# A change to a kernel

A Trainium2 kernel in raw Bass. Each change is traced through the code before it is run; then its result is given, and at the end why.

## The inputs

From the reference program:

~~~python
kernel_name = 'mk_xattn_ffn_d4_seqx_r8_8037a9'
~~~

The reference program's inputs, by name, type and shape:

~~~text
x: float32 [32, 56, 128]
ctx_768: float32 [32, 1500, 96]
mask_BxS2_bf1: bool [32, 1500]
L0_xattn_Wq: float32 [128, 128]
L0_xattn_bq: float32 [128]
L0_xattn_Wkv: float32 [256, 96]
L0_xattn_bkv: float32 [256]
L0_xattn_Wo: float32 [128, 128]
L0_xattn_bo: float32 [128]
L0_ffn_gate_w: float32 [9, 128]
L0_ffn_dyn_gate_w: float32 [8, 64, 128]
L0_ffn_dyn_up_w: float32 [8, 64, 128]
L0_ffn_dyn_down_w: float32 [8, 128, 64]
L0_ffn_sh_gate_w: float32 [1, 256, 128]
L0_ffn_sh_up_w: float32 [1, 256, 128]
L0_ffn_sh_down_w: float32 [1, 128, 256]
L1_xattn_Wq: float32 [128, 1024]
L1_xattn_Wk: float32 [96, 1024]
L1_xattn_Wv: float32 [96, 1024]
L1_xattn_Wo: float32 [1024, 128]
L1_xattn_bo: float32 [128]
L1_ffn_router_w: float32 [4, 128, 4]
L1_ffn_router_b: float32 [4, 4]
L1_ffn_ln_g: float32 [4, 4, 128]
L1_ffn_ln_b: float32 [4, 4, 128]
L1_ffn_w1: float32 [4, 4, 128, 512]
L1_ffn_b1: float32 [4, 4, 512]
L1_ffn_w2: float32 [4, 4, 512, 128]
L1_ffn_b2: float32 [4, 4, 128]
L2_xattn_Wq: float32 [128, 128]
L2_xattn_Wk: float32 [96, 128]
L2_xattn_Wv: float32 [96, 128]
L2_xattn_Wo: float32 [128, 128]
L2_ffn_Wg: float32 [8, 128]
L2_ffn_W1: float32 [8, 256, 128]
L2_ffn_W2: float32 [8, 256, 128]
L2_ffn_W3: float32 [8, 128, 256]
L3_xattn_Wq: float32 [128, 128]
L3_xattn_bq: float32 [128]
L3_xattn_Wk: float32 [96, 128]
L3_xattn_bk: float32 [128]
L3_xattn_Wv: float32 [96, 128]
L3_xattn_bv: float32 [128]
L3_ffn_weight: float32 [128, 128]
L3_ffn_bias: float32 [128]
~~~

## The kernel

This version passes the check below. Parts that the changes do not touch are left out, as marked.

~~~python
from contextlib import ExitStack
import concourse.bass as bass
from concourse import mybir
F32 = mybir.dt.float32
F32R = mybir.dt.float32r
U8 = mybir.dt.uint8
U32 = mybir.dt.uint32
ALU = mybir.AluOpType
ACT = mybir.ActivationFunctionType
AX = mybir.AxisListType
P = 128
D = 128
B, L = 32, 56
S, C = 1500, 96
T = B * L
NT = T // P
KT, NK = 12, 125
BANKS, BK = 3, 500
GT = KT // BANKS
CR = C + 2
CO = C + 1
PAIR = 2 * L
NP = B // 2
TC = 448
# ... lines 25 to 27 left out
HEADS = 16
# ... lines 29 to 31 left out
class Stage:
    def __init__(self, nc, ctx, name):
        self.nc, self.ctx, self.name, self.sems = nc, ctx, name, []
# ... lines 35 to 39 left out
    def sb(self, name, shape, dt=F32):
        return self.ctx.enter_context(self.nc.sbuf_tensor(f"{self.name}_{name}", shape, dt))
    def ps(self, name, shape):
        return self.ctx.enter_context(self.nc.psum_tensor(f"{self.name}_{name}", shape, F32))
    def sem(self, name):
        self.sems.append(self.nc.alloc_semaphore(f"{self.name}_{name}"))
        return self.sems[-1]
# ... lines 47 to 53 left out
def constants(nc, g):
    with ExitStack() as ctx:
        st = Stage(nc, ctx, "const")
        cleared, dved = st.sem("cleared"), st.sem("dve")
        block = ctx.enter_context(nc.Block())
        @block.vector
        def _(dve):
            link = chain(dve, dved)
            link(dve.memset(g.ones[:], 1.0))
            link(dve.memset(g.zeros[:], 0.0))
            link(dve.memset(g.xnt[:, T:T + 2 * PAIR], 0.0))
            link(dve.memset(g.half[:], -0.5))
        @block.gpsimd
        def _(pool):
# ... lines 68 to 81 left out
            def band(tile, cols, width, n):
# ... lines 83 to 85 left out
                pool.affine_select(out=tile, in_=tile, compare_op=ALU.is_ge, fill=0.0, base=width - 1,
                                   pattern=[[width, cols]], channel_multiplier=-1).then_inc(cleared, 1)
            band(g.hm8[:], 16, 8, 10)
            band(g.hm64[:], 2, 64, 12)
            for tile, cols, width in picks:
                v = tile[:].rearrange("e (c w) -> e c w", w=width)
                pool.affine_select(out=v, in_=v, compare_op=ALU.is_equal, fill=0.0, base=0,
                                   pattern=[[-1, cols], [0, width]], channel_multiplier=1).then_inc(cleared, 1)
# ... lines 94 to 98 left out
def context_prep(nc, g, ctx_d, mask_d, ctx_t):
    with ExitStack() as ctx:
        st = Stage(nc, ctx, "cprep")
# ... lines 102 to 104 left out
        ps = [st.ps(f"ps{n}", [P, 512]) for n in range(6)]
        loaded = [st.sem(f"loaded{n}") for n in range(2)]
        stored = [st.sem(f"stored{n}") for n in range(2)]
        mask_in, mask_done, mask_out = st.sem("mask_in"), st.sem("mask_done"), st.sem("mask_out")
        turned, kept, ones = st.sem("turned"), st.sem("kept"), st.sem("ones")
        block = ctx.enter_context(nc.Block())
        ctx_v = ctx_d.rearrange("b (p t) c -> p b (t c)", t=KT)
        @block.sync
        def _(sp):
# ... lines 114 to 117 left out
            sp.dma_start(ctx_t[:, C + 1, :], maskf[:]).then_inc(mask_out, 16)
            with sp.Fori(1, NP) as i:
                for h in range(2):
                    sp.wait_ge(turned, 6 * i - 3 + 3 * h - 0)
# ... lines 122 to 126 left out
        def _(pe):
            def pair(i, first):
                for h in range(2):
                    pe.wait_ge(loaded[h], 16 * (i + 1))
                    for k in range(BANKS):
# ... lines 132 to 136 left out
                        m.then_inc(turned, 1)
# ... lines 138 to 141 left out
        def _(dve):
# ... lines 143 to 149 left out
            def pair(i, first):
                for h in range(2):
                    for k in range(BANKS):
                        dve.wait_ge(turned, 6 * i + 3 * h + k + 1)
                        if not first and k == 0:
                            dve.wait_ge(stored[h], 16 * i)
                        dve.tensor_copy(tr[0:C, h, k * BK:(k + 1) * BK], ps[3 * h + k][0:C, 0:BK]).then_inc(kept, 1)
# ... lines 157 to 160 left out
        def _(act):
            act.wait_ge(ones, 1)
            with act.Fori(0, NP) as i:
                for h in range(2):
                    act.wait_ge(kept, 6 * i + 3 * h + 3)
                    act.dma_start(ctx_t[bass.ds(2 * i + h, 1), 0:CO, :].rearrange("o r s -> (o r) s"), tr[:, h, :]
                                  ).then_inc(stored[h], 16)
            for h in range(2):
                act.wait_ge(stored[h], 16 * NP)
def renorm(nc, g, name, base, addt=None, scale=None, raw_t=None, norm=True):
    with ExitStack() as ctx:
        st = Stage(nc, ctx, name)
# ... lines 173 to 176 left out
        turned, based, raw_turned, dved = st.sem("turned"), st.sem("based"), st.sem("raw_turned"), st.sem("dved")
        raw_kept, powed, back, varred, normed = (st.sem(x) for x in ("raw_kept", "powed", "back", "varred", "normed"))
        kept = st.sem("kept")
        groups = [(n, 4 * n, min(4 * n + 4, NT)) for n in range(4)]
        block = ctx.enter_context(nc.Block())
# ... lines 182 to 184 left out
        def _(pe):
            for n, a, b in groups if addt is not None else ():
                for t in range(a, b):
                    m = pe.transpose(psa[n][:, t - a, :], addt[:, t * P:(t + 1) * P], g.ident[:])
                m.then_inc(turned, 1)
            for n, a, b in groups if raw_t is not None else ():
                if addt is not None:
                    pe.wait_ge(based, n + 1)
                for t in range(a, b):
                    m = pe.transpose(psb[n][:, t - a, :], base[:, t, :], g.ident[:])
                m.then_inc(raw_turned, 1)
            for n, a, b in groups if norm else ():
                pe.wait_ge(normed, n + 1)
                if raw_t is not None:
                    pe.wait_ge(raw_kept, n + 1)
                for t in range(a, b):
                    m = pe.transpose(psb[n][:, t - a, :], g.xn[:, t, :], g.ident[:])
                m.then_inc(back, 1)
        @block.vector
        def _(dve):
            link = chain(dve, dved)
            for n, a, b in groups:
                v = base[:, a:b, :]
                if scale is not None:
                    link(dve.tensor_tensor(v, v, bc(scale, a, b), ALU.mult))
                if addt is not None:
                    dve.wait_ge(turned, n + 1)
                    dve.tensor_tensor(v, v, psa[n][:, 0:b - a, :], ALU.add).then_inc(based, 1)
                    dve.wait_ge(based, n + 1)
                if norm:
                    link(dve.tensor_reduce(mu[:, a:b], v, AX.X, ALU.add))
                    link(dve.tensor_scalar(mu[:, a:b], mu[:, a:b], 1.0 / D, None, ALU.mult))
                    link(dve.tensor_tensor(xc[:, a:b, :], v, bc(mu, a, b), ALU.subtract))
                    link(dve.tensor_tensor(sq[:, a:b, :], xc[:, a:b, :], xc[:, a:b, :], ALU.mult))
                    link(dve.tensor_reduce(var[:, a:b], sq[:, a:b, :], AX.X, ALU.add))
                    dve.tensor_scalar(var[:, a:b], var[:, a:b], 1.0 / D, EPS, ALU.mult, ALU.add).then_inc(varred, 1)
            for n, a, b in groups if norm else ():
                dve.wait_ge(powed, n + 1)
                dve.tensor_tensor(g.xn[:, a:b, :], xc[:, a:b, :], bc(rstd, a, b), ALU.mult).then_inc(normed, 1)
        @block.gpsimd
        def _(pool):
            for n, a, b in groups if norm else ():
                pool.wait_ge(varred, n + 1)
                pool.tensor_tensor(rstd[:, a:b], var[:, a:b], g.half[:, a:b], ALU.pow).then_inc(powed, 1)
        @block.scalar
        def _(act):
            for n, a, b in groups if raw_t is not None else ():
                act.wait_ge(raw_turned, n + 1)
                act.activation(raw_t[:, a * P:b * P].rearrange("p (t c) -> p t c", c=P), psb[n][:, 0:b - a, :],
                               ACT.Copy).then_inc(raw_kept, 1)
            for n, a, b in groups if norm else ():
# ... lines 236 to 247 stand in the diff
            st = Stage(nc, ctx, name + "w")
            buf = {n: st.sb(n, shape) for n, shape, _ in loads}
# ... lines 250 to 256 stand in the diff
            moves = [(tile[n], f, src) for n, _, ls in loads for f, src in ls]
            moves += [(tile[n], f, src) for n, f, src in masked["direct"]]
            jobs = [(lambda s=s: s(tile), None, w, n, lambda d=d: d(tile), 1.0) for s, w, n, d in turns]
            nturn = len(jobs)
            hg = min(hc, 5 if hc < 5 else 4)
            for k in range(kc):
                for h0 in range(0, hc, hg):
                    a, b = k * hc + h0, k * hc + h0 + hg
                    jobs.append((lambda k=k: tile["wq"][:, k, :], lambda a=a, b=b: wkm[:, a:b, :], D, hg * CR,
                                 lambda a=a, b=b: a_w[:, a:b, :], scale))
            if q_bias:
# ... lines 268 to 274 stand in the diff
            block = ctx.enter_context(nc.Block())
            @block.sync
            def _(sp):
                sp.wait_ge(cleared, len(clears))
                for t, f, src in moves:
                    with nc.allow_non_contiguous_dma(reason="biases as columns"):
                        sp.dma_start(f(t), src).then_inc(loaded, 16)
                sp.wait_ge(loaded, 16 * len(moves))
            @block.tensor
            def _(pe):
                pe.wait_ge(loaded, 16 * len(moves))
                for n, (lhs, rhs, rows, cols, _, _) in enumerate(jobs):
                    if n >= 8:
                        pe.wait_ge(kept, n - 7)
                    if n == nturn:
                        pe.wait_ge(mixed, 1 if vo_direct else 2)
                    if rhs is None:
                        src = lhs()
                        k = src.shape[0]
                        m = pe.transpose(ps[n % 8][0:rows, 0:cols], src, g.ident[0:k, 0:k])
                    else:
                        m = pe.matmul(ps[n % 8][0:rows, 0:cols], lhs(), rhs(), start=True, stop=True)
                    m.then_inc(made, 1)
            @block.vector
            def _(dve):
                for n, (t, v) in enumerate(clears):
                    dve.memset(t, v).then_inc(cleared, 1)
                    dve.wait_ge(cleared, n + 1)
                if heads == HEADS:
                    hm = g.hm8 if kc == 1 else g.hm64
                for n, (_, _, rows, cols, dst, sc) in enumerate(jobs):
                    if n == nturn:
                        dve.wait_ge(kept, nturn) if nturn else None
                        dve.wait_ge(loaded, 16 * len(moves))
# ... lines 309 to 314 stand in the diff
                                ins = dve.tensor_copy(d4, s4)
                            else:
                                m4 = hm[:, 0:hc].rearrange("p (k h c) -> p k h c", k=1, c=1)
                                ins = dve.tensor_tensor(d4, s4.broadcast_to([P, kc, hc, w]),
                                                        m4.broadcast_to([P, kc, hc, w]), ALU.mult)
                            ins.then_inc(mixed, 1)
                    dve.wait_ge(made, n + 1)
                    out, src = dst(), ps[n % 8][0:rows, 0:cols]
# ... lines 323 to 328 stand in the diff
        slots = 2 * gp
        nu = 2 * HEADS * L // P if full else gp
        total = nu * ng
        tg = gp * PAIR
        hq = min(heads, TC // PAIR)
        nq = heads // hq
        width = heads * L if full else P // 2
        with ExitStack() as ctx:
            st = Stage(nc, ctx, name + "m")
            raw = st.sb("raw", [CR, slots, S])
            cxt = st.sb("cxt", [CR, slots, 2, S], F32R)
            cn = st.sb("cn", [NK, slots, KT, CO])
            q32 = st.sb("q32", [CR, TC])
            qhi, qlo = (st.sb(n, [CR, slots, width if full else P], F32R) for n in ("qhi", "qlo"))
            prob = st.sb("prob", [P, 2, S])
            prob_t = st.sb("prob_t", [NK, 2, KT, P])
            bank_max, neg_max = st.sb("bank_max", [P, 2, BANKS]), st.sb("neg_max", [P, 2])
            den, on = st.sb("den", [P, 2]), st.sb("on", [P, 2, CO])
            on_t = st.sb("on_t", [CO, slots, width])
            ps_s = st.ps("ps_s", [P, BANKS, 512])
            ps_t = [st.ps(f"ps_t{n}", [P, 512]) for n in range(2)]
            ps_o, ps_r, ps_q = st.ps("ps_o", [P, 512]), st.ps("ps_r", [P, 512]), st.ps("ps_q", [P, 512])
            ctx_in = [st.sem(f"ctx_in{h}") for h in range(slots)]
            ctxt_in = [st.sem(f"ctxt_in{h}") for h in range(slots)]
            high_made = [st.sem(f"high_made{h}") for h in range(slots)]
            low_made = [st.sem(f"low_made{h}") for h in range(slots)]
            (ones_set, scored, bank_maxed, maxed, exped, turned, kept_dve, kept_act, summed, denned, normed,
             o_turned, o_kept, q_made, q_added, q_kept, projected, out_kept) = (st.sem(x) for x in (
                 "ones_set", "scored", "bank_maxed", "maxed", "exped", "turned", "kept_dve", "kept_act", "summed",
                 "denned", "normed", "o_turned", "o_kept", "q_made", "q_added", "q_kept", "projected", "out_kept"))
            ctx_v = ctx_d.rearrange("b (p t) c -> p b t c", t=KT)
            block = ctx.enter_context(nc.Block())
            def sequences(u):
                u %= nu
                return [u * slots // nu] if full else [2 * u, 2 * u + 1]
            def first_of(u):
                return not full or u % nu % (nu // 2) == 0
            def used(h):
                return (h + 1) * nu // 2 if full else h // 2 + 1
            peel = -(-4 // nu)
            behind = 1 + 3 // nu
            def steps(eng, step):
                for i in range(peel):
# ... lines 372 to 381 left out
            def live(i, u, lag):
                return not isinstance(i, int) or 0 <= nu * i + u - lag < total
            def later(i, u, lag):
                return not isinstance(i, int) or nu * i + u - lag > 0
            def low_part(eng, i, h):
                eng.wait_ge(high_made[h], i + 1)
                eng.tensor_tensor(cxt[:, h, 1, :], raw[:, h, :], cxt[:, h, 0, :].bitcast(F32), ALU.subtract
                                  ).then_inc(low_made[h], 1)
            @block.sync
            def _(sp):
                sp.wait_ge(ones_set, 3)
                def load_turned(i, first):
                    for h in range(slots):
                        if not first:
                            sp.wait_ge(low_made[h], i)
                        sp.dma_start(raw[:, h, :], ctx_t[bass.ds(slots * i + h, 1), :, :].rearrange("o r s -> (o r) s")
                                     ).then_inc(ctxt_in[h], 16)
                def load(i, first):
                    for h in range(slots):
                        if not first:
                            sp.wait_ge(summed, nu * i - nu + used(h))
                        sp.dma_start(cn[:, h, :, 0:C],
                                     ctx_v[:, bass.ds(slots * i + h, 1), :, :].rearrange("p o t c -> p (o t) c")
                                     ).then_inc(ctx_in[h], 16)
# ... lines 406 to 412 left out
                for h in range(slots):
                    sp.wait_ge(ctx_in[h], 16 * ng)
                    sp.wait_ge(ctxt_in[h], 16 * ng)
            @block.gpsimd
            def _(pool):
                def split(i, first):
                    for h in range(slots):
                        if full:
                            pool.wait_ge(ctxt_in[h], 16 * (i + 1))
                            if not first:
                                pool.wait_ge(scored, BANKS * (nu * i - nu + used(h)))
                            pool.tensor_tensor(cxt[:, h, 0, :], raw[:, h, :],
                                               g.zeros[0:CR, 0:1].broadcast_to([CR, S]), ALU.add).then_inc(high_made[h], 1)
# ... lines 426 to 431 left out
            def _(pe):
                def queries(i, q):
                    n = nq * i + q
                    if not isinstance(n, int) or n > 0:
                        pe.wait_ge(q_kept, n)
                    if q == 0 and (not isinstance(i, int) or i > behind):
                        pe.wait_ge(out_kept, i - behind)
# ... lines 439 to 441 left out
                    m.then_inc(q_made, 1)
                def scores(i, u):
                    v = nu * i + u
                    for h in sequences(u) if first_of(u) else ():
                        pe.wait_ge(low_made[h], i + 1)
                    if u == 0:
                        pe.wait_ge(q_kept, nq * (i + 1))
                    for k in range(BANKS):
                        if later(i, u, 0):
                            pe.wait_ge(exped, BANKS * (v - 1) + k + 1)
                        keys = slice(k * BK, (k + 1) * BK)
                        for h in sequences(u):
                            at = (slice(u * P - h * width, (u + 1) * P - h * width)) if full else slice(0, P)
# ... lines 455 to 458 left out
                        m.then_inc(scored, 1)
                def turn(i, u, k):
                    v = nu * i + u
                    pe.wait_ge(exped, BANKS * v + k + 1)
                    if k < 2:
                        if later(i, u, 0):
                            pe.wait_ge(*((kept_dve, 2 * v) if k == 0 else (kept_act, v)))
                    else:
                        pe.wait_ge(kept_dve, 2 * v + 1)
# ... lines 468 to 471 left out
                    m.then_inc(turned, 1)
                def sums(i, u):
                    v = nu * i + u
                    pe.wait_ge(kept_dve, 2 * v + 2)
                    pe.wait_ge(kept_act, v + 1)
                    for h in sequences(u) if first_of(u) else ():
                        pe.wait_ge(ctx_in[h], 16 * (i + 1 + (u // nu)))
# ... lines 479 to 481 left out
                    part = P // len(hs)
                    for n, h in enumerate(hs):
                        at = slice(n * part, (n + 1) * part)
# ... lines 485 to 494 left out
                def project(i):
                    pe.wait_ge(o_kept, nu * (i + 1))
                    n = nq * (i + behind + 1)
                    pe.wait_ge(q_kept, min(n, nq * (ng + 1)) if isinstance(i, int) else n)
                    for h in range(heads):
                        m = pe.matmul(ps_q[:, 0:tg], vo[:, h, :], on_t[:, :, h * L:(h + 1) * L],
                                      start=(h == 0), stop=(h == heads - 1))
                    m.then_inc(projected, 1)
                def step(i, u):
# ... lines 504 to 523 left out
            def _(dve):
                def queries(i):
                    for q in range(nq):
                        n = nq * i + q
                        src = ps_q[0:CR, 0:hq * tg].rearrange("p (h b l) -> p b h l", h=hq, b=slots)
                        mid = q32[:, 0:hq * tg].rearrange("p (b h l) -> p b h l", b=slots, h=hq)
                        bias = cb[:, q * hq:(q + 1) * hq].rearrange("p (b h l) -> p b h l", b=1, l=1)
# ... lines 531 to 533 left out
                        if full:
                            cols = slice(q * hq * L, (q + 1) * hq * L)
# ... lines 536 to 548 left out
                def maxima(i, u):
# ... lines 550 to 558 left out
                def keep(i, u, k):
                    v = nu * i + u
                    dve.wait_ge(turned, BANKS * v + k + 1)
                    if later(i, u, 1):
                        dve.wait_ge(summed, v - 1)
                    dve.tensor_copy(prob_t[:, u % 2, k * GT:(k + 1) * GT, :],
                                    ps_t[(BANKS * u + k) % 2][0:NK, :].rearrange("p (t r) -> p t r", t=GT)
                                    ).then_inc(kept_dve, 1)
# ... lines 567 to 576 left out
                def step(i, u):
# ... lines 578 to 598 left out
            def _(act):
# ... lines 600 to 603 left out
                def exps(i, u):
                    s = u % 2
                    v = nu * i + u
                    act.wait_ge(maxed, v + 1)
                    if later(i, u, 1):
                        act.wait_ge(turned, BANKS * (v - 1))
                    for k in range(BANKS):
                        act.activation(prob[:, s, k * BK:(k + 1) * BK], ps_s[:, k, 0:BK], ACT.Exp,
                                       bias=neg_max[:, s:s + 1]).then_inc(exped, 1)
                def keep(i, u):
                    v = nu * i + u
                    act.wait_ge(turned, BANKS * (v + 1))
                    if later(i, u, 1):
                        act.wait_ge(summed, v - 1)
                    act.activation(prob_t[:, u % 2, 2 * GT:KT, :],
                                   ps_t[(BANKS * u + 2) % 2][0:NK, :].rearrange("p (t r) -> p t r", t=GT),
                                   ACT.Copy).then_inc(kept_act, 1)
                def o_keep(i, u):
# ... lines 622 to 625 left out
                    flat = on_t[:].rearrange("p b c -> p (b c)")
                    act.activation(flat[:, u % nu * P:(u % nu + 1) * P], ps_r[0:CO, 0:P], ACT.Copy
                                   ).then_inc(o_kept, 1)
                def out(i):
                    act.wait_ge(projected, i + 1)
                    act.activation(g.addt[:, bass.ds(i * tg, tg)], ps_q[:, 0:tg], ACT.Identity,
                                   bias=ob[:, 0:1]).then_inc(out_kept, 1)
                def step(i, u):
# ... lines 634 to 655 left out
def logits(nc, g, name, xt, experts, w_dram, b_dram, w_turned, out):
    with ExitStack() as ctx:
        st = Stage(nc, ctx, name)
        raw, w, bias = st.sb("raw", [16, D]), st.sb("w", [D, experts]), st.sb("bias", [1, experts])
        psw, psl = st.ps("psw", [P, 512]), st.ps("psl", [P, NT, experts])
        loaded, turned, kept, made, done = (st.sem(x) for x in ("loaded", "turned", "kept", "made", "done"))
        n_in = 1 + (b_dram is not None)
        block = ctx.enter_context(nc.Block())
        @block.sync
        def _(sp):
            if b_dram is not None:
                sp.dma_start(bias[:], b_dram.rearrange("(o e) -> o e", o=1)).then_inc(loaded, 16)
            sp.dma_start(w[:] if w_turned else raw[0:experts, :], w_dram).then_inc(loaded, 16)
            sp.wait_ge(loaded, 16 * n_in)
# ... lines 670 to 681 left out
        def _(dve):
            if not w_turned:
                dve.wait_ge(turned, 1)
                dve.tensor_copy(w[:], psw[:, 0:experts]).then_inc(kept, 1)
            dve.wait_ge(made, 1)
            dve.tensor_copy(out, psl[:, :, :]).then_inc(done, 1)
def turn_weights(nc, g, name, experts, src, dst):
    with ExitStack() as ctx:
        st = Stage(nc, ctx, name)
        ps = [st.ps(f"ps{n}", [P, 512]) for n in range(4)]
        made, kept = st.sem("made"), st.sem("kept")
        block = ctx.enter_context(nc.Block())
        @block.tensor
        def _(pe):
            for n in range(4):
                for t in range(4 * n, min(4 * n + 4, NT)):
                    m = pe.transpose(ps[n][0:experts, (t % 4) * P:(t % 4 + 1) * P], src[:, t, :], g.ident[:])
                m.then_inc(made, 1)
        @block.vector
        def _(dve):
            for n in range(4):
                a, b = 512 * n, min(512 * n + 512, T)
                dve.wait_ge(made, n + 1)
                dve.tensor_copy(dst[0:experts, a:b], ps[n][0:experts, 0:b - a]).then_inc(kept, 1)
def route_mixer(nc, g, full, gw):
    with ExitStack() as ctx:
        st = Stage(nc, ctx, "mixer")
# ... lines 709 to 715 left out
        ps = st.ps("ps", [P, 512])
        pst = st.ps("pst", [P, 512])
        dved, asked, exped, masked, counted = (st.sem(x) for x in ("dved", "asked", "exped", "masked", "counted"))
        block = ctx.enter_context(nc.Block())
        exps = []
        @block.vector
        def _(dve):
# ... lines 723 to 737 left out
            done = [1 + 2 * NT]
# ... lines 739 to 803 left out
        def _(act):
            for n, tile in enumerate(exps):
                act.wait_ge(asked, n + 1)
                act.activation(tile, tile, ACT.Exp).then_inc(exped, 1)
        @block.tensor
        def _(pe):
            pe.wait_ge(masked, 1)
            m = mask[:].rearrange("p t e -> p (t e)")
            pe.matmul(ps[:, 0:NT * 8], g.tri[:], m, start=True, stop=True)
            pe.matmul(pst[:, 0:NT * 8], g.ones[:], m, start=True, stop=True).then_inc(counted, 1)
def route_top2(nc, g, name, lg, experts, of_probs, w, wsum):
    with ExitStack() as ctx:
        st = Stage(nc, ctx, name)
# ... lines 817 to 820 left out
        dved, asked, exped = st.sem("dved"), st.sem("asked"), st.sem("exped")
        block = ctx.enter_context(nc.Block())
# ... lines 823 to 858 left out
        def _(act):
            act.wait_ge(asked, 1)
            t = v[:, :, 0:experts if of_probs else 2]
            act.activation(t, t, ACT.Exp).then_inc(exped, 1)
def gated_mlp(nc, g, name, packs, up_srcs, down_srcs, pick, experts, gwt):
    with ExitStack() as outer:
        so = Stage(nc, outer, name)
# ... lines 866 to 876 left out
            def _(sp):
                for w, k, n, src in up_srcs:
                    sp.dma_start(raw[w][:, k:k + n, :], src.rearrange("(k p) d -> p k d", p=P)).then_inc(loaded, 16)
                for k, n, src in down_srcs:
                    sp.dma_start(raw[2][:, k * P:(k + n) * P].rearrange("d (e i) -> d e i", e=src.shape[0]),
                                 src.rearrange("e d i -> d e i")).then_inc(loaded, 16)
                sp.wait_ge(loaded, 16 * n_in)
            @block.tensor
            def _(pe):
                pe.wait_ge(loaded, 16 * n_in)
                for n, (src, _) in enumerate(jobs):
                    if n >= 8:
                        pe.wait_ge(kept, n - 7)
                    pe.transpose(ps[n % 8][:, 0:P], src, g.ident[:]).then_inc(made, 1)
            @block.vector
            def _(dve):
                for n, (_, dst) in enumerate(jobs):
                    dve.wait_ge(made, n + 1)
                    dve.tensor_copy(dst, ps[n % 8][:, 0:P]).then_inc(kept, 1)
# ... lines 896 to 964 left out
        st = Stage(nc, ctx, name)
# ... lines 966 to 969 left out
        loaded, scaled, upped, gelued, summed, spread_, wkept, yed, added = (st.sem(x) for x in (
            "loaded", "scaled", "upped", "gelued", "summed", "spread", "wkept", "yed", "added"))
        half = st.sem("half")
        block = ctx.enter_context(nc.Block())
# ... lines 974 to 1032 left out
            def scale(c, e, first):
                m = 4 * c + e
                if not (first and e < 2):
                    dve.wait_ge(upped, 4 * (m - 1))
                dve.tensor_scalar(xe[:, e % 2, :], g.xnt[:, bass.ds(c * TC, TC)], lng[:, e:e + 1], lnb[:, e:e + 1],
                                  ALU.mult, ALU.add).then_inc(scaled, 1)
# ... lines 1039 to 1062 left out
        st = Stage(nc, ctx, "mx")
# ... lines 1064 to 1066 left out
        turned, kept, made, done = st.sem("turned"), st.sem("kept"), st.sem("made"), st.sem("done")
        ps = [st.ps(f"ps{n}", [P, 512]) for n in range(8)]
        t = [st.sb(f"t{n}", [P, NT, D]) for n in range(4)]
        sc, rs = st.sb("sc", [P, NT * 4]), st.sb("rs", [P, NT * 4])
        block = ctx.enter_context(nc.Block())
        @block.sync
        def _(sp):
            sp.dma_start(w[:, 0, :], w_d).then_inc(loaded, 16)
            with nc.allow_non_contiguous_dma(reason="bias as a column"):
                sp.dma_start(b[:], col(b_d)).then_inc(loaded, 16)
            sp.wait_ge(loaded, 32)
# ... lines 1078 to 1127 left out
        def _(act):
            act.wait_ge(loaded, 32)
            for c in range(NC):
                act.wait_ge(made, c + 1)
                act.activation(g.addt[:, c * TC:(c + 1) * TC], ps[c][:, 0:TC], ACT.Identity, bias=b[:, 0:1]
                               ).then_inc(done, 1)
# ... lines 1134 to 1137 left out
        st = Stage(nc, ctx, "g")
        g = Globals()
        g.x, g.xn = st.sb("x", [P, NT, D]), st.sb("xn", [P, NT, D])
        g.xnt, g.addt = st.sb("xnt", [D, T + 2 * PAIR]), st.sb("addt", [D, T])
        g.ident, g.ones, g.tri = st.sb("ident", [P, P]), st.sb("ones", [P, P]), st.sb("tri", [P, P])
        g.hm8, g.hm64, g.iota8 = st.sb("hm8", [P, 16]), st.sb("hm64", [P, 2]), st.sb("iota8", [P, 8])
        g.pick_f0, g.pick_f1, g.pick_f2 = st.sb("pick_f0", [9, 768]), st.sb("pick_f1", [4, 512]), st.sb("pick_f2", [8, 2048])
        g.half = st.sb("half", [P, NT])
        g.zeros = st.sb("zeros", [P, 16])
        ctx_t = nc.dram_tensor("ctx_t", [B, CR, S], F32, kind="Internal").ap()
# ... lines 1148 to 1153 left out
                def _(sp):
                    sp.dma_start(g.x[:], a["x"].rearrange("b l d -> (b l) d").rearrange("(t p) d -> p t d", p=P)
                                 ).then_inc(loaded, 16)
                    sp.wait_ge(loaded, 16)
# ... lines 1158 to 1221 left out
                    def _(dve):
                        dve.tensor_copy(hid[:], g.xn[:]).then_inc(copied, 1)
# ... lines 1224 to 1287 left out
                def _(sp):
                    sp.dma_start(out.rearrange("b l d -> (b l) d").rearrange("(t p) d -> p t d", p=P), g.x[:]
                                 ).then_inc(stored, 16)
                    sp.wait_ge(stored, 16)
# ... lines 1292 to 1315 left out
~~~

## The check

Each version is built for the chip and then run in the instruction-level simulator with its race detector on. The run must end, and the outputs must be finite and agree with the reference within bounds. A version can fail by a data race, a semaphore race, a deadlock, NaN or inf, wrong values, a read of memory that it has not written, or a refusal by the build. The simulator fills memory that was never written with NaN and refuses most reads of bytes that still belong to an earlier tile.

## Change 1, to the kernel above

~~~diff
--- before.py
+++ after.py
@@ -236,12 +236,341 @@
                 act.wait_ge(back, n + 1)
                 act.activation(g.xnt[:, a * P:b * P].rearrange("p (t c) -> p t c", c=P), psb[n][:, 0:b - a, :],
                                ACT.Copy).then_inc(kept, 1)
+def attend_by_values(nc, g, name, ctx_t, a_w, cb, ob, wv, wo4):
+    nu, seq = 2 * HEADS * L // P, HEADS * L // P
+    quads, dims = 4, P // HEADS
+    qr, qd = HEADS * L // quads, P // quads
+    total = nu * NP
+    hq = TC // PAIR
+    nq = HEADS // hq
+    ends = [-(-qr * (x + 1) // P) - 1 for x in range(quads)]
+    with ExitStack() as ctx:
+        st = Stage(nc, ctx, name + "m")
+        raw = st.sb("raw", [CR, 2, S])
+        cxt = st.sb("cxt", [CR, 2, 2, S], F32R)
+        vals = st.sb("vals", [NK, 2, KT, P])
+        q32 = st.sb("q32", [CR, TC])
+        qhi, qlo = (st.sb(n, [CR, 2, HEADS * L], F32R) for n in ("qhi", "qlo"))
+        prob, prob_n = st.sb("prob", [P, 2, S]), st.sb("prob_n", [P, 2, S])
+        prob_t = st.sb("prob_t", [NK, KT, HEADS * L])
+        bank_max, neg_max = st.sb("bank_max", [P, 2, BANKS]), st.sb("neg_max", [P, 2])
+        bank_den, den, rec = st.sb("bank_den", [P, 2, BANKS]), st.sb("den", [P, 2]), st.sb("rec", [P, 2])
+        own = st.sb("own", [P, quads])
+        picked = st.sb("picked", [P, 2, qr])
+        av = st.sb("av", [P, quads, 2, L])
+        ps_s = st.ps("ps_s", [P, BANKS, 512])
+        ps_t = [st.ps(f"ps_t{n}", [P, 512]) for n in range(2)]
+        ps_o, ps_v, ps_q = st.ps("ps_o", [P, 512]), st.ps("ps_v", [P, 512]), st.ps("ps_q", [P, 512])
+        ctxt_in = [st.sem(f"ctxt_in{h}") for h in range(2)]
+        high_made = [st.sem(f"high_made{h}") for h in range(2)]
+        low_made = [st.sem(f"low_made{h}") for h in range(2)]
+        (own_made, scored, bank_maxed, maxed, exped, summed_up, inverted, scaled_pool, scaled_act, turned, kept_dve,
+         kept_act, summed, picked_out, av_made, v_made, v_kept, q_made, q_added, q_kept, projected, out_kept) = (
+            st.sem(x) for x in (
+                "own_made", "scored", "bank_maxed", "maxed", "exped", "summed_up", "inverted", "scaled_pool",
+                "scaled_act", "turned", "kept_dve", "kept_act", "summed", "picked_out", "av_made", "v_made", "v_kept",
+                "q_made", "q_added", "q_kept", "projected", "out_kept"))
+        block = ctx.enter_context(nc.Block())
+        def steps(eng, step):
+            for u in range(nu):
+                step(0, u)
+            with eng.Fori(1, NP) as i:
+                for u in range(nu):
+                    step(i, u)
+            for u in range(4):
+                step(NP, u)
+        def live(i, u, lag):
+            return not isinstance(i, int) or 0 <= nu * i + u - lag < total
+        def later(i, u, lag):
+            return not isinstance(i, int) or nu * i + u - lag > 0
+        def quad_after(u):
+            return ends.index(u % seq) if u % seq in ends else None
+        def quads_before(i, u, n):
+            return quads * (2 * i + u // seq) + n
+        def free_rows(eng, i, u):
+            if not isinstance(i, int) or nu * i + u >= seq:
+                last = (u % seq * P + P - 1) // qr
+                eng.wait_ge(summed, quads * (2 * i + u // seq - 1) + last + 1)
+        def values_due(u):
+            return (u // 4, u % 4) if u < 8 and u % 4 < BANKS else None
+        @block.sync
+        def _(sp):
+            sp.wait_ge(own_made, 1)
+            def load(i, first):
+                for h in range(2):
+                    if not first:
+                        sp.wait_ge(low_made[h], i)
+                        sp.wait_ge(v_made, 2 * BANKS * i - BANKS * (1 - h))
+                    sp.dma_start(raw[:, h, :], ctx_t[bass.ds(2 * i + h, 1), :, :].rearrange("o r s -> (o r) s")
+                                 ).then_inc(ctxt_in[h], 16)
+            load(0, True)
+            with sp.Fori(1, NP) as i:
+                load(i, False)
+            for h in range(2):
+                sp.wait_ge(ctxt_in[h], 16 * NP)
+        @block.gpsimd
+        def _(pool):
+            def split(i, h, first):
+                pool.wait_ge(ctxt_in[h], 16 * (i + 1))
+                if not first:
+                    pool.wait_ge(scored, BANKS * (nu * i - seq * (1 - h)))
+                pool.tensor_tensor(cxt[:, h, 0, :], raw[:, h, :], g.zeros[0:CR, 0:1].broadcast_to([CR, S]), ALU.add
+                                   ).then_inc(high_made[h], 1)
+                pool.wait_ge(high_made[h], i + 1)
+                pool.tensor_tensor(cxt[:, h, 1, :], raw[:, h, :], cxt[:, h, 0, :].bitcast(F32), ALU.subtract
+                                   ).then_inc(low_made[h], 1)
+            def pair(i, first, last):
+                for u in range(nu):
+                    v = nu * i + u
+                    s = u % 2
+                    pool.wait_ge(inverted, v + 1)
+                    if later(i, u, 1):
+                        pool.wait_ge(turned, BANKS * (v - 1))
+                    w = (BANKS - 1) * BK
+                    pool.tensor_tensor(prob_n[:, s, 0:w], prob[:, s, 0:w], rec[:, s:s + 1].broadcast_to([P, w]),
+                                       ALU.mult).then_inc(scaled_pool, 1)
+                    if u == 1:
+                        split(i, 1, first)
+                    if u == seq and not last:
+                        split(i + 1, 0, False)
+            split(0, 0, True)
+            pair(0, True, False)
+            with pool.Fori(1, NP - 1) as i:
+                pair(i, False, False)
+            pair(NP - 1, False, True)
+        @block.tensor
+        def _(pe):
+            def queries(i, q):
+                n = nq * i + q
+                if not isinstance(n, int) or n > 0:
+                    pe.wait_ge(q_kept, n)
+                if q == 0 and (not isinstance(i, int) or i > 1):
+                    pe.wait_ge(out_kept, i - 1)
+                for h in range(hq):
+                    m = pe.matmul(ps_q[0:CR, h * PAIR:(h + 1) * PAIR], a_w[:, q * hq + h, :],
+                                  g.xnt[:, bass.ds(i * PAIR, PAIR)], start=True, stop=True)
+                m.then_inc(q_made, 1)
+            def scores(i, u):
+                v, h = nu * i + u, u // seq
+                if u % seq == 0:
+                    pe.wait_ge(low_made[h], i + 1)
+                if u == 0:
+                    pe.wait_ge(q_kept, nq * (i + 1))
+                rows = slice((u % seq) * P, (u % seq + 1) * P)
+                for k in range(BANKS):
+                    if later(i, u, 0):
+                        pe.wait_ge(exped, BANKS * (v - 1) + k + 1)
+                    keys = slice(k * BK, (k + 1) * BK)
+                    for part, w in ((qhi, 0), (qhi, 1), (qlo, 0)):
+                        m = pe.matmul(ps_s[:, k, 0:BK], part[:, h, rows], cxt[:, h, w, keys],
+                                      start=(part is qhi and w == 0), stop=(part is qlo))
+                    m.then_inc(scored, 1)
+            def values(i, h, k):
+                n = 2 * BANKS * i + BANKS * h + k
+                pe.wait_ge(ctxt_in[h], 16 * (i + 1))
+                if not isinstance(n, int) or n > 0:
+                    pe.wait_ge(v_kept, n)
+                for q in range(GT):
+                    t = k * GT + q
+                    m = pe.matmul(ps_v[0:NK, q * P:(q + 1) * P], raw[0:CO, h, t * NK:(t + 1) * NK], wv[:],
+                                  start=True, stop=True)
+                m.then_inc(v_made, 1)
+            def turn(i, u, k):
+                v = nu * i + u
+                if k == 0:
+                    pe.wait_ge(scaled_pool, v + 1)
+                if k == BANKS - 1:
+                    pe.wait_ge(scaled_act, v + 1)
+                if k < 2:
+                    if later(i, u, 0):
+                        pe.wait_ge(*((kept_dve, 2 * v) if k == 0 else (kept_act, v)))
+                else:
+                    pe.wait_ge(kept_dve, 2 * v + 1)
+                for q in range(GT):
+                    t = k * GT + q
+                    m = pe.transpose(ps_t[(BANKS * u + k) % 2][0:NK, q * P:(q + 1) * P],
+                                     prob_n[:, u % 2, t * NK:(t + 1) * NK], g.ident[:])
+                m.then_inc(turned, 1)
+            def sums(i, u, n):
+                v, h = nu * i + u, u % nu // seq
+                pe.wait_ge(kept_dve, 2 * v + 2)
+                pe.wait_ge(kept_act, v + 1)
+                if n == 0:
+                    pe.wait_ge(v_kept, 2 * BANKS * i + BANKS * (u // seq + 1))
+                done = quads_before(i, u, n)
+                if not isinstance(done, int) or done > 1:
+                    pe.wait_ge(picked_out, done - 1)
+                for k in range(BANKS):
+                    for q in range(GT):
+                        at = slice(q * qd, (q + 1) * qd)
+                        m = pe.matmul(ps_o[at, n % 2 * 256:n % 2 * 256 + qr],
+                                      vals[:, h, k * GT + q, n * qd:(n + 1) * qd],
+                                      prob_t[:, k * GT + q, n * qr:(n + 1) * qr],
+                                      start=(k == 0), stop=(k == BANKS - 1), tile_position=(0, q * qd))
+                m.then_inc(summed, 1)
+            def project(i):
+                pe.wait_ge(av_made, 2 * quads * (i + 1))
+                n = nq * (i + 2)
+                pe.wait_ge(q_kept, min(n, nq * (NP + 1)) if isinstance(i, int) else n)
+                for n in range(quads):
+                    m = pe.matmul(ps_q[:, 0:PAIR], wo4[:, n, :], av[:, n, :, :], start=(n == 0), stop=(n == quads - 1))
+                m.then_inc(projected, 1)
+            def step(i, u):
+                if live(i, u, 0):
+                    scores(i, u)
+                if live(i, u, 2):
+                    turn(i, u - 2, 0)
+                    turn(i, u - 2, 1)
+                if (u - 4) % nu == nu - 1 and live(i, u, 4):
+                    project(i + (u - 4) // nu)
+                if live(i, u, 0) and values_due(u):
+                    values(i, *values_due(u))
+                if live(i, u, 0) and u == nu - 1:
+                    for q in range(nq):
+                        queries(i + 1, q)
+                if live(i, u, 3) and quad_after(u - 3) is not None:
+                    sums(i, u - 3, quad_after(u - 3))
+                if live(i, u, 2):
+                    turn(i, u - 2, 2)
+            for q in range(nq):
+                queries(0, q)
+            steps(pe, step)
+        @block.vector
+        def _(dve):
+            def queries(i):
+                for q in range(nq):
+                    n = nq * i + q
+                    src = ps_q[0:CR, 0:hq * PAIR].rearrange("p (h b l) -> p b h l", h=hq, b=2)
+                    mid = q32[:, 0:hq * PAIR].rearrange("p (b h l) -> p b h l", b=2, h=hq)
+                    bias = cb[:, q * hq:(q + 1) * hq].rearrange("p (b h l) -> p b h l", b=1, l=1)
+                    dve.wait_ge(q_made, n + 1)
+                    dve.tensor_tensor(mid, src, bias.broadcast_to([CR, 2, hq, L]), ALU.add).then_inc(q_added, 1)
+                    cols = slice(q * hq * L, (q + 1) * hq * L)
+                    flat = q32[:, 0:hq * PAIR].rearrange("p (b c) -> p b c", b=2)
+                    dve.wait_ge(q_added, 2 * n + 1)
+                    dve.tensor_copy(qhi[:, :, cols], flat).then_inc(q_added, 1)
+                    dve.wait_ge(q_added, 2 * (n + 1))
+                    dve.tensor_tensor(qlo[:, :, cols], flat, qhi[:, :, cols].bitcast(F32), ALU.subtract
+                                      ).then_inc(q_kept, 1)
+            def maxima(i, u):
+                s = u % 2
+                v = nu * i + u
+                for k in range(BANKS):
+                    dve.wait_ge(scored, BANKS * v + k + 1)
+                    dve.tensor_reduce(bank_max[:, s, k:k + 1], ps_s[:, k, 0:BK], AX.X, ALU.max).then_inc(bank_maxed, 1)
+                dve.wait_ge(bank_maxed, BANKS * (v + 1))
+                dve.tensor_reduce(neg_max[:, s:s + 1], bank_max[:, s, :], AX.X, ALU.max, negate=True
+                                  ).then_inc(maxed, 1)
+            def keep(i, u, k):
+                v = nu * i + u
+                dve.wait_ge(turned, BANKS * v + k + 1)
+                free_rows(dve, i, u)
+                at = u % seq * P
+                dve.tensor_copy(prob_t[:, k * GT:(k + 1) * GT, at:at + P],
+                                ps_t[(BANKS * u + k) % 2][0:NK, :].rearrange("p (t r) -> p t r", t=GT)
+                                ).then_inc(kept_dve, 1)
+            def invert(i, u):
+                s = u % 2
+                v = nu * i + u
+                dve.wait_ge(exped, BANKS * (v + 1))
+                dve.tensor_reduce(den[:, s:s + 1], bank_den[:, s, :], AX.X, ALU.add).then_inc(summed_up, 1)
+                dve.wait_ge(summed_up, v + 1)
+                if later(i, u, 1):
+                    dve.wait_ge(scaled_pool, v - 1)
+                    dve.wait_ge(scaled_act, v - 1)
+                dve.reciprocal(rec[:, s:s + 1], den[:, s:s + 1]).then_inc(inverted, 1)
+            def pick(i, u, n):
+                done = quads_before(i, u, n)
+                h = u % nu // seq
+                dve.wait_ge(summed, done + 1)
+                dve.tensor_tensor(picked[:, n % 2, :].rearrange("p (h q) -> p h q", h=quads),
+                                  ps_o[:, n % 2 * 256:n % 2 * 256 + qr].rearrange("p (h q) -> p h q", h=quads),
+                                  own[:].rearrange("p (h o) -> p h o", o=1).broadcast_to([P, quads, L]), ALU.mult
+                                  ).then_inc(picked_out, 1)
+                dve.wait_ge(picked_out, done + 1)
+                if n == 0 and h == 0 and (not isinstance(i, int) or i > 0):
+                    dve.wait_ge(projected, i)
+                dve.tensor_reduce(av[:, n, h, :], picked[:, n % 2, :].rearrange("p (h q) -> p q h", h=quads), AX.X,
+                                  ALU.add).then_inc(av_made, 1)
+            def step(i, u):
+                if live(i, u, 0):
+                    maxima(i, u)
+                if live(i, u, 2):
+                    keep(i, u - 2, 0)
+                    keep(i, u - 2, 1)
+                if live(i, u, 0):
+                    invert(i, u)
+                if live(i, u, 0) and u == nu - 1:
+                    queries(i + 1)
+                if live(i, u, 3) and quad_after(u - 3) is not None:
+                    pick(i, u - 3, quad_after(u - 3))
+            dve.tensor_reduce(own[:], g.hm8[:].rearrange("p (j h) -> p h j", h=quads), AX.X, ALU.add
+                              ).then_inc(own_made, 1)
+            dve.wait_ge(own_made, 1)
+            queries(0)
+            steps(dve, step)
+        @block.scalar
+        def _(act):
+            def exps(i, u):
+                s = u % 2
+                v = nu * i + u
+                act.wait_ge(maxed, v + 1)
+                if later(i, u, 1):
+                    act.wait_ge(scaled_pool, v - 1)
+                    act.wait_ge(scaled_act, v - 1)
+                for k in range(BANKS):
+                    act.activation(prob[:, s, k * BK:(k + 1) * BK], ps_s[:, k, 0:BK], ACT.Exp,
+                                   bias=neg_max[:, s:s + 1], accum_out=bank_den[:, s, k:k + 1]).then_inc(exped, 1)
+            def scale(i, u):
+                s = u % 2
+                v = nu * i + u
+                act.wait_ge(inverted, v + 1)
+                if later(i, u, 1):
+                    act.wait_ge(turned, BANKS * (v - 1))
+                w = (BANKS - 1) * BK
+                act.activation(prob_n[:, s, w:S], prob[:, s, w:S], ACT.Copy, scale=rec[:, s:s + 1]
+                               ).then_inc(scaled_act, 1)
+            def keep(i, u):
+                v = nu * i + u
+                act.wait_ge(turned, BANKS * (v + 1))
+                free_rows(act, i, u)
+                at = u % seq * P
+                act.activation(prob_t[:, 2 * GT:KT, at:at + P],
+                               ps_t[(BANKS * u + 2) % 2][0:NK, :].rearrange("p (t r) -> p t r", t=GT),
+                               ACT.Copy).then_inc(kept_act, 1)
+            def keep_values(i, h, k):
+                act.wait_ge(v_made, 2 * BANKS * i + BANKS * h + k + 1)
+                if not isinstance(i, int) or i > 0:
+                    act.wait_ge(summed, 2 * quads * i - quads * (1 - h))
+                act.activation(vals[:, h, k * GT:(k + 1) * GT, :],
+                               ps_v[0:NK, :].rearrange("p (t r) -> p t r", t=GT), ACT.Copy).then_inc(v_kept, 1)
+            def out(i):
+                act.wait_ge(projected, i + 1)
+                act.activation(g.addt[:, bass.ds(i * PAIR, PAIR)], ps_q[:, 0:PAIR], ACT.Identity,
+                               bias=ob[:, 0:1]).then_inc(out_kept, 1)
+            def step(i, u):
+                if live(i, u, 0):
+                    exps(i, u)
+                if (u - 4) % nu == nu - 1 and live(i, u, 4):
+                    out(i + (u - 4) // nu)
+                if live(i, u, 0) and values_due(u):
+                    keep_values(i, *values_due(u))
+                if live(i, u, 1):
+                    scale(i, u - 1)
+                if live(i, u, 2):
+                    keep(i, u - 2)
+            steps(act, step)
 def attention(nc, g, name, ctx_d, ctx_t, heads, kc, scale, loads, turns, masked, q_bias, o_bias, mask_row, vo_direct):
     hc = heads // kc
+    by_values = heads == HEADS and kc == 1
     with ExitStack() as outer:
         so = Stage(nc, outer, name)
         a_w = so.sb("a", [P, heads, CR])
-        vo = so.sb("vo", [CO, heads, D])
+        if by_values:
+            wv = so.sb("wv", [CO, P])
+            wo4 = so.sb("wo4", [P, 4, D])
+        else:
+            vo = so.sb("vo", [CO, heads, D])
         cb = so.sb("cb", [CR, heads])
         ob = so.sb("ob", [P, 1])
         with ExitStack() as ctx:
@@ -250,7 +579,11 @@
             wkm, wvm = st.sb("wkm", [P, heads, CR]), st.sb("wvm", [P, heads, CO])
             ps = [st.ps(f"ps{n}", [P, 512]) for n in range(8)]
             cleared, loaded, made, kept, mixed = (st.sem(x) for x in ("cleared", "loaded", "made", "kept", "masked"))
-            tile = dict(buf, wkm=wkm, wvm=wvm, a=a_w, vo=vo, cb=cb, ob=ob)
+            tile = dict(buf, wkm=wkm, wvm=wvm, a=a_w, cb=cb, ob=ob)
+            if by_values:
+                rep = st.sb("rep", [P, 4, 4, P // 4])
+            else:
+                tile["vo"] = vo
             clears = [(tile[n][:], v) for n, v in masked["clear"]]
             if mask_row:
                 clears += [(cb[C:CR, :], 1.0), (cb[C:CO, :], 0.0)]
@@ -268,7 +601,12 @@
                 for h in range(heads):
                     jobs.append((lambda h=h: wkm[:, h, :], lambda: tile["bq"][:, 0:1], CR, 1,
                                  lambda h=h: cb[:, h:h + 1], scale))
-            if not vo_direct:
+            if by_values:
+                jobs.append((lambda: tile["wvT"][:, 0, :], None, CO, P, lambda: wv[:], 1.0))
+                for n in range(4):
+                    jobs.append((lambda n=n: rep[:, n, :, :], lambda: tile["wo"][:, 0, :], P, D,
+                                 lambda n=n: wo4[:, n, :], 1.0))
+            elif not vo_direct:
                 for h in range(heads):
                     jobs.append((lambda h=h: wvm[:, h, :], lambda h=h: tile["wo"][:, h // hc, :], CO, D,
                                  lambda h=h: vo[:, h, :], 1.0))
@@ -309,6 +647,10 @@
                         for q, (dst_w, src_w, w) in enumerate(((wkm, "wkT", CR), (wvm, "wvT", CO))):
                             if q == 1 and vo_direct:
                                 continue
+                            if q == 1 and by_values:
+                                dve.tensor_copy(rep[:], g.ident[:].rearrange("p (n o c) -> p n o c", n=4, o=1)
+                                                .broadcast_to([P, 4, 4, P // 4])).then_inc(mixed, 1)
+                                continue
                             s4 = tile[src_w][:, :, :].rearrange("p k (o c) -> p k o c", o=1)
                             d4 = dst_w[:, :, :].rearrange("p (k h) c -> p k h c", k=kc)
                             if heads == 1:
@@ -323,6 +665,9 @@
                     if len(out.shape) == 3:
                         src = src.rearrange("p (a b) -> p a b", a=out.shape[1])
                     dve.tensor_scalar(out, src, sc, None, ALU.mult).then_inc(kept, 1)
+        if by_values:
+            attend_by_values(nc, g, name, ctx_t, a_w, cb, ob, wv, wo4)
+            return
         full = heads == HEADS
         gp = 1 if full else 2
         ng = NP // gp
~~~

### Trace

1. The hunks in order.
 - A new `attend_by_values`: new SBUF tiles, eight PSUM banks (`ps_s` 3, `ps_t` 2, `ps_o`, `ps_v`, `ps_q`), 28 semaphores.
 - `attention`: `by_values` replaces `vo` [97,16,128] by `wv` [97,128] and `wo4` [128,4,128].
 - `tile` loses `vo`, and `rep` [128,4,4,32] appears.
 - Jobs: one transpose into `wv` and four matmuls into `wo4`.
 - The second `mixed` increment comes from the copy into `rep`.
 - An early `return` after the new function.

2. Constants: `nu`=14, `seq`=7, `qr`=224, `qd`=32, `nq`=4, `total`=224, `ends`=[1,3,5,6]. PSUM uses all 8 banks. SBUF bytes per partition: printed globals about 44640, attention tiles 8900, stage 135096 (`prob_t` 43008, `cxt` 24000, two `prob` tiles 24000, `qhi`/`qlo` 14336, `vals` 12288, `raw` 12000, the rest small). That is about 188.6 KB of roughly 213 KB, so space closes with about 24 KB spare.

3. Weights. `rep[p,n,o,c]` is `ident[p,32n+c]`, so `wo4[32o+c,n,:]` is row 32n+c of `wo`, replicated over o. PE waits `mixed` 2 before those jobs, and the `rep` copy makes the second increment. `wv` is the transpose of `wvT`, [128,97] to [97,128]. Whether `vo_direct` is set for sixteen heads is not printed; the surrounding job code fits it being false.

4. Arithmetic. `prob_t` columns are head*56+l. Quad n holds heads 4n..4n+3 and value columns 32n..32n+31. The matmul for q writes partitions 32q.. with key tiles 4k+q, so four groups hold partial key sums. `own[p,h]` sums `hm8[p,4j+h]`, which is 1 when (p//8)%4==h. `pick` therefore keeps each head's own 8 dims and `project` sums the four replicas through `wo4`. The `vals` bias comes from row 96, included by `raw[0:CO]`. Normalisation precedes the sums. The algebra closes.

5. Accumulation bits. q is the inner loop, so four groups are open in one bank. Each is in its own 32-partition quadrant, and the Trainium skill's PSUM page says `first_mm` clears bank × written quadrants only. The other 256-column half holds a finished group whose data is not cleared. This closes.

6. Score and probability buffers. `exps` v=2 waits `scaled_pool` 1 and `scaled_act` 1, so `prob[0]` of v=0 is consumed. Pool for v=2 waits `turned` 3, so `prob_n[0]` is free; ACT `scale` does likewise. `rec[s]` is rewritten after both scalers of v-2. Turn k=0 and k=1 read columns 0..999 (Pool, `scaled_pool` v+1); k=2 reads 1000..1499 (`scaled_act` v+1). `ps_t` banks alternate, with `kept_dve` 2v, `kept_act` v and `kept_dve` 2v+1 guarding reuse. Closed.

7. `prob_t` reuse. Keep u=8 writes rows 128..255, so `last`=1 and the wait is `summed` 2: quads 0 and 1 of the previous sequence are read. Keep u=12, written as u=-2 of the next pair, waits 4(2i-2)+4, its predecessor's four quads. All those sums stand earlier on PE. Sums u=1 reads rows 0..223 after `kept_dve` 4 and `kept_act` 2, which cover rows 0..255. Closed.

8. Values. `values_due` gives h=0 at u=0..2 and h=1 at u=4..6. `keep_values(i,0,k)` waits `summed` 8i-4, and h=1 waits 8i; the last sum of pair i-1 stands at step 2 of pair i, ahead of u=4. Sums n=0 waits `v_kept` 6i+3 or 6i+6. `raw` reload waits `low_made` and `v_made` 6i-3 or 6i, so both readers are done. `cxt` splitting waits `scored` 42i for h=1 and 42i-21 for h=0. Closed.

9. Is there a cycle? PE step 13 issues `queries(i+1)`, which needs DVE after `invert(13)`; that needs `exps(13)`, first in ACT's step 13 and fed by maxima already scored. Project of pair i-1 stands at step 3 and needs `av_made` 8i, whose last picks are at DVE step 2. The tail steps (16,0..3) run turn, sums n=2 and n=3, then `project(15)` with `q_kept` min(68,68), reached because `queries(16)` reads the zeroed 112 columns at 1792. Pool's split at u=1 needs h=1 loaded, which depends only on the previous pair. No cycle appears.

10. `av` and `ps_q`. The first pick of pair i waits `projected` i; `queries(i+1)` waits `out_kept` i. Both protect earlier readers.

11. `ps_o` halves. `sums` waits `picked_out` done-1, so pick done-1 need not be over when PE writes the other 256 columns of the same bank. Does another wait order them? Quad 0 stands at step 4 and quad 1 at step 6: turn(4,0) waits `kept_dve` 8, from DVE step 5 after that pick. Quads 2 and 3 stand at steps 8 and 9: step 9 waits `kept_dve` 14, made by DVE step 8 before its pick, and `exped` 27, also before it. So pick 2 and sums 3 share a bank with no semaphore order. The bytes are disjoint (0..223 and 256..479).

12. Can they overlap in time? DVE's pick follows `invert(8)`, which waits `exped` 27, and `summed` 3, already met when PE leaves step 8. PE after the same `exped` 27 still runs three 500-column matmuls and eight transposes before sums(6). DVE has two tiny operations and one 224-element multiply. The pick should finish well before. The skill's PSUM page makes a real collision an error, so this is a hazard by rule, though not on the expected schedule or on any shared byte.

13. Legality. Pool touches SBUF only, DVE's `pick` takes one PSUM input, fp32 writes go to PSUM, and output start partitions 0/32/64/96 match `tile_position`. ACT Copy with a per-partition `scale` is within what the skill says an ACTIVATE takes. `accum_out` writes separate columns per bank and is read after `exped`.

14. Weighing. Every byte-level reuse found is guarded. The riskiest access is `sums` into the other half of `ps_o`: its bytes are freed by `pe.wait_ge(picked_out, done - 1)`, while bank sharing with pick done-1 is separated only by timing. The forecast is a pass, with a reported bank conflict as the main alternative.

Verdict before the run: it passes the check (chance of passing: 66 in 100).

### Result

The version failed with a data race.

~~~text
PsumBankConflict: PSUM bank conflict (core 0): PE WRITE(a0m_ps_o) and the earlier DVE READ(a0m_ps_o) both use PSUM bank 5, partitions 0-31, and nothing orders them: the earlier instruction is DVE instruction #246 and engine PE is only synchronized with DVE instructions through #243.
Prior Instruction I-2649 : DVE TensorTensor wait:S[a0m_summed]>=3 out=[dt.float32@a0m_picked_set:[[448, 128], [1, 224]]] in=[dt.float32@a0m_ps_o_set:[[512, 128], [1, 224]], dt.float32@a0m_own_set:[[4, 128], [1, 4], [0, 56]]] op=AluOpType.mult  update:S[a0m_picked_out]++1
Current Instruction I-1334 :  PE Matmult wait:S[a0m_picked_out]>=2 out=[dt.float32@a0m_ps_o_set+256:[[512, 32], [1, 224]]] in=[dt.float32@a0m_prob_t_set+672:[[10752, 125], [1, 224]], dt.float32@a0m_vals_set+96:[[3072, 125], [1, 32]]] start_tensor_calc=True stop_tensor_calc=False tile_size=(128, 32) tile_position=(0, 0) 
~~~

## Trying a fix

Step 11 found this fault: DVE #246, waiting `summed` 3, is its pick 2; the PE write at `ps_o+256`, waiting `picked_out` 2, is its sums 3. Synchronization through #243 stops short of that pick. The repair must make each quad wait for the immediately preceding pick.

~~~diff
--- before.py
+++ after.py
@@ -399,6 +399,6 @@
                     pe.wait_ge(v_kept, 2 * BANKS * i + BANKS * (u // seq + 1))
                 done = quads_before(i, u, n)
-                if not isinstance(done, int) or done > 1:
-                    pe.wait_ge(picked_out, done - 1)
+                if not isinstance(done, int) or done > 0:
+                    pe.wait_ge(picked_out, done)
                 for k in range(BANKS):
                     for q in range(GT):
~~~

Waiting for `picked_out` `done` ends every earlier read of the `ps_o` bank before PE writes either half. The risk is a new cycle: but quad 3 at PE step 9 needs only DVE step 8, whose inputs PE issued by step 8, and the pairs at steps 1 and 2 behave alike. No count or space changes. What remains is a fault hidden behind this one in later steps, loop iterations or output values. Chance of passing: 78 in 100.

The patched version passed the check.

The run confirms that with `picked_out` `done` the kernel ends, without a race or deadlock and with values within bounds; the patched version was not run on a chip. The patch cures the fault, since the earlier wait never covered the latest pick. It gives up the overlap between the read of `ps_o` by quad 2's pick and the sums of quad 3. The sums of the other quads were already ordered after the pick before them, through `kept_dve`. The halves `n % 2 * 256` remain, and no longer buy anything.

## Why change 1 failed

The rule that decides the case is on the Trainium skill's PSUM page: order two engines by bank × quadrant, not by address. The lines that break it are new with change 1.

On a chip the page says overlapping accesses raise `PSUM_COLLISION`, with wrong reads even at disjoint columns. Whether these two overlap in time was not run; no semaphore prevents it, so the hazard is real.

The trace in hindsight. Step 11 found the exact pair, "pick 2 and sums 3 share a bank with no semaphore order". Step 12 then set it aside: "The pick should finish well before." That assumed instruction lengths could stand in for order. The check runs a race detector, which the result shows judges synchronization and not expected timing, and the PSUM page cited in step 12 asks for a semaphore by bank. The printed waits already settled the case, because step 11 had found no other wait for quads 2 and 3.

Step 14 repeated the error by calling the bank sharing "separated only by timing" and still forecasting a pass. Step 5's treatment of the `has_written` bits holds, but it concerns PE's own writes only and gives no licence to share the bank between engines. Step 9 named no cycle, and the patched version with its tighter wait ran to the end.

To carry over. When a change lets two engines use one PSUM bank, as this double buffer does, require a semaphore order between every access by one engine and every access by another to that bank and quadrant, even at disjoint columns. Expected timing does not supply that order.
